# A change to a kernel

A Trainium2 kernel in Tile for eight cores. Each change is traced through the code before it is run; then its result is given, and at the end why.

## The inputs

From the reference program:

~~~python
kernel_name = 'mk_macaron_d1_jaxref_r4_6d1dfb'
~~~

The reference program's inputs, by name, type and shape, before any split over the cores:

~~~text
L0_attn_x: bfloat16 [4, 1024, 256]
L0_attn_proj_w: bfloat16 [2, 256, 1024]
L0_attn_proj_b: bfloat16 [2, 1024]
L0_attn_reto_w: bfloat16 [2, 256, 256]
L0_attn_reto_b: bfloat16 [2, 256]
L0_attn_ln1_g: bfloat16 [2, 256]
L0_attn_ln1_b: bfloat16 [2, 256]
L0_attn_ln2_g: bfloat16 [2, 256]
L0_attn_ln2_b: bfloat16 [2, 256]
L0_attn_ffn1_w: bfloat16 [2, 256, 1024]
L0_attn_ffn1_b: bfloat16 [2, 1024]
L0_attn_ffn2_w: bfloat16 [2, 1024, 256]
L0_attn_ffn2_b: bfloat16 [2, 256]
L0_attn_lnf_g: bfloat16 [256]
L0_attn_lnf_b: bfloat16 [256]
L0_ffn_router_w: bfloat16 [256, 16]
L0_ffn_router_bias: bfloat16 [16]
L0_ffn_expert_gate_w: bfloat16 [15, 256, 128]
L0_ffn_expert_up_w: bfloat16 [15, 256, 128]
L0_ffn_expert_down_w: bfloat16 [15, 128, 256]
L0_ffn_conv_w: bfloat16 [128, 256, 3]
L0_ffn_shared_up_w: bfloat16 [256, 128]
L0_ffn_shared_down_w: bfloat16 [128, 256]
~~~

## The kernel

This version passes the check below.

~~~python
import numpy as np
import concourse.bass as bass
import concourse.tile as tile
from concourse import mybir
from concourse.libnrt import PhysicalAddress, get_dma_mask_from_physical, logical_to_physical_core_id
F32 = mybir.dt.float32
BF = mybir.dt.bfloat16
F16 = mybir.dt.float16
ACT = mybir.ActivationFunctionType
ALU = mybir.AluOpType
AX = mybir.AxisListType
EPS = 1e-5
NE = 15
T = 256
NB = 3
DVE_EVERY = 2
AHEAD = 200
GROUP = [list(range(8))]
def input_shard_spec():
    return {"L0_attn_x": (("core_a", "core_b"), None, None)}
def _consts():
    head = np.arange(256) // 16
    gam = 1.0 - 2.0 ** (-5.0 - head.astype(np.float64))
    n = np.arange(T)
    def chan(a):
        return a.reshape(2, 128, -1).transpose(1, 0, 2).reshape(128, -1)
    gq = chan(gam[:, None] ** (n[None, :] - 128.0))
    gk = chan(gam[:, None] ** (128.0 - n[None, :]))
    g = np.concatenate([gq, gk], 1).astype(np.float32)
    p = np.arange(128)
    blk = (p[:, None] // 16 == p[None, :] // 16).astype(np.float64)
    pm = ((p[:, None] % 32) // 16 == (np.arange(32)[None, :] // 16)).astype(np.float64)
    ev = ((p // 16) % 2 == 0).astype(np.float64)[:, None]
    f = np.concatenate([ev, 1 - ev, pm, blk], 1).astype(np.float32)
    sel = np.zeros((16, NE, 128))
    for e in range(NE):
        sel[e, e, :] = 1.0
    sel = sel.reshape(16, NE * 128).astype(np.float16)
    r = np.zeros((2, 128, 12), np.float32)
    g256 = chan((gam ** 256)[:, None])
    for par in range(2):
        r[par, :, 0:2] = g256 if par else 0.0
        r[par, :, 2:4] = g256 ** 3 if par else g256
        r[par, :, 4:6] = g256 ** 2
        r[par, :, 6:8] = g256 if par else 0.0
        r[par, :, 8] = par
        r[par, :, 9] = 1 - par
        r[par, :, 10] = par
        r[par, :, 11] = 1.0
        r[par, 0:2, 11] = par
    return g, f, sel, r.reshape(2 * 128, 12)
def kernel(tc, ins, outs):
    nc = tc.nc
    g_np, f_np, s_np, r_np = _consts()
    g_d = nc.inline_tensor(g_np, name="c_g")
    f_d = nc.inline_tensor(f_np, name="c_f")
    s_d = nc.inline_tensor(s_np, name="c_s")
    r_d = nc.inline_tensor(r_np, name="c_r")
    x_d = ins["L0_attn_x"][0]
    out = outs[0]
    with (
        tc.sbuf_pool(name="const", bufs=1) as cp,
        tc.sbuf_pool(name="wts", bufs=1) as wp,
        tc.sbuf_pool(name="act", bufs=1) as ap,
        tc.sbuf_pool(name="work", bufs=3) as wk,
        tc.sbuf_pool(name="small", bufs=3) as sm,
        tc.psum_pool(name="ps", bufs=4) as ps,
    ):
        body = tc.block(name="body", schedule_with_timeline_sim=True)
        body.__enter__()
        vpid = nc.vector.partition_id()
        partner = (vpid // 2) * 2 + (1 - vpid % 2)
        dum = cp.tile([1, 2], F32, name="dum")
        nc.vector.memset(dum[:], 0.0)
        nc.scalar.activation(dum[:], dum[:], ACT.Silu)
        xb = [ap.tile([128, 2, 256], BF, name=f"xb{s}") for s in range(2)]
        xq = ap.tile([128, 2, 2, 256], BF, name="xq", tag="gathered1_B")
        nc.sync.dma_start(xq[:], x_d[0:2 * T, :].rearrange("(q t p) d -> p q t d", p=128, t=2))
        cf = cp.tile([128, f_np.shape[1]], F32, name="cf")
        nhalf = cp.tile([128, 4], F32, name="nhalf")[:]
        nc.gpsimd.memset(nhalf, -0.5)
        def on_diagonal(dt, name, op=ALU.is_equal):
            t = cp.tile([128, 128], dt, name=name)
            nc.gpsimd.memset(t[:], 1.0)
            nc.gpsimd.affine_select(t[:], t[:], pattern=[[1, 128]], compare_op=op, fill=0.0, base=0, channel_multiplier=-1)
            return t[:]
        ident32 = on_diagonal(F32, "ident32")
        ident = on_diagonal(F16, "ident")
        par = nc.sync.partition_id() % 2
        rw = wp.tile([128, 2, 16], BF, name="rw")
        nc.scalar.dma_start(rw[:], ins["L0_ffn_router_w"][:, :].rearrange("(p j) e -> p j e", j=2))
        xh = ap.tile([4, 256], BF, name="xh")
        nc.vector.tensor_copy(xb[0][:], xq[:, bass.ds(vpid % 2, 1), :, :].rearrange("p q t d -> p (q t) d"))
        nc.scalar.dma_start(xh[0:2, :], x_d[T - 2:T, :])
        gw = wp.tile([128, NE, 2, 128], BF, name="gw")
        uw = wp.tile([128, NE, 2, 128], BF, name="uw")
        dw = wp.tile([128, NE, 256], BF, name="dw")
        def load_experts(e0, e1):
            es = slice(e0, e1)
            nc.sync.dma_start(gw[:, es], ins["L0_ffn_expert_gate_w"][es].rearrange("e (p j) i -> p e j i", j=2))
            nc.sync.dma_start(uw[:, es], ins["L0_ffn_expert_up_w"][es].rearrange("e (p j) i -> p e j i", j=2))
            nc.sync.dma_start(dw[:, es], ins["L0_ffn_expert_down_w"][es].rearrange("e i h -> i e h"))
        load_experts(0, 2)
        rb = wp.tile([128, 16], BF, name="rb")
        nc.scalar.dma_start(rb[:], ins["L0_ffn_router_bias"][:].partition_broadcast(128))
        sel = cp.tile([16, NE, 128], F16, name="sel")
        nc.scalar.dma_start(sel[:], s_d[:, :].rearrange("p (e m) -> p e m", m=128))
        load_experts(2, 4)
        nc.sync.dma_start(xb[1][:], x_d[bass.ds(par * T + 2 * T, T), :].rearrange("(t p) d -> p t d", p=128))
        nc.sync.dma_start(xh[2:4, :], x_d[bass.ds(par * T + 2 * T - 2, 2), :])
        load_experts(4, 7)
        load_experts(7, 11)
        load_experts(11, 15)
        fac = cp.tile([128, 12], F32, name="fac")
        nc.sync.dma_start(fac[:], r_d[bass.ds(par * 128, 128), :])
        cw = ap.tile([128, 768], BF, name="cw", tag="gathered0_B")
        nc.sync.dma_start(cw[:], ins["L0_ffn_conv_w"][:, :, :].rearrange("i h k -> i (h k)"))
        suw = wp.tile([128, 2, 128], BF, name="suw")
        nc.sync.dma_start(suw[:], ins["L0_ffn_shared_up_w"][:, :].rearrange("(p j) i -> p j i", j=2))
        sdw = wp.tile([128, 256], BF, name="sdw")
        nc.sync.dma_start(sdw[:], ins["L0_ffn_shared_down_w"][:, :])
        ev = cf[:, 0:1]
        od = cf[:, 1:2]
        pmask = cf[:, 2:34]
        blk = cf[:, 34:162]
        vec = cp.tile([52, 128], BF, name="vec")
        row = 0
        vrow = {}
        for nm in ("ln1_g", "ln1_b", "ln2_g", "ln2_b"):
            nc.sync.dma_start(vec[row:row + 4, :], ins["L0_attn_" + nm][:, :].rearrange("l (j p) -> (l j) p", p=128))
            vrow[nm] = row
            row += 4
        for nm in ("proj_b", "ffn1_b"):
            nc.sync.dma_start(vec[row:row + 16, :], ins["L0_attn_" + nm][:, :].rearrange("l (j p) -> (l j) p", p=128))
            vrow[nm] = row
            row += 16
        nvec = row
        gg = cp.tile([128, 2, 2, T], F32, name="gg")
        nc.sync.dma_start(gg[:], g_d[:, :].rearrange("p (a j n) -> p a j n", a=2, j=2))
        nc.sync.dma_start(cf[:], f_d[:, :])
        pw, ow, f1w, f2w = [], [], [], []
        frow = cp.tile([128, 2 * 256], BF, name="frow")
        nc.vector.memset(frow[:], 0.0)
        for l in range(2):
            t = wp.tile([128, 2, 1024], BF, name=f"pw{l}")
            nc.sync.dma_start(t[:], ins["L0_attn_proj_w"][l].rearrange("(j p) n -> p j n", p=128))
            pw.append(t)
            nc.sync.dma_start(frow[0:1, l * 256:l * 256 + 256], ins["L0_attn_proj_b"][l:l + 1, 512:768])
            t = wp.tile([128, 2, 256], BF, name=f"ow{l}")
            nc.sync.dma_start(t[:], ins["L0_attn_reto_w"][l].rearrange("(j p) n -> p j n", p=128))
            ow.append(t)
            t = wp.tile([128, 2, 1024], BF, name=f"f1w{l}")
            nc.sync.dma_start(t[:], ins["L0_attn_ffn1_w"][l].rearrange("(j p) n -> p j n", p=128))
            f1w.append(t)
            t = wp.tile([128, 8, 256], BF, name=f"f2w{l}")
            nc.sync.dma_start(t[:], ins["L0_attn_ffn2_w"][l].rearrange("(j p) n -> p j n", p=128))
            f2w.append(t)
        obias = cp.tile([128, 4, 256], BF, name="obias")
        for l in range(2):
            nc.sync.dma_start(obias[:, 2 * l], ins["L0_attn_reto_b"][l:l + 1, :].rearrange("o d -> (o d)").partition_broadcast(128))
            nc.sync.dma_start(obias[:, 2 * l + 1], ins["L0_attn_ffn2_b"][l:l + 1, :].rearrange("o d -> (o d)").partition_broadcast(128))
        lnf = cp.tile([128, 2, 256], BF, name="lnf")
        nc.sync.dma_start(lnf[:, 0], ins["L0_attn_lnf_g"][:].partition_broadcast(128))
        nc.sync.dma_start(lnf[:, 1], ins["L0_attn_lnf_b"][:].partition_broadcast(128))
        identb = on_diagonal(BF, "identb")
        caus = on_diagonal(F16, "caus", ALU.is_ge)
        ones = cp.tile([128, 128], BF, name="ones")
        nc.vector.memset(ones[:], 0.0)
        nc.vector.memset(ones[0:1, :], 1.0)
        vpads = []
        for s in range(2):
            v = ap.tile([128, 2, 8, 64], F16, name=f"vpad{s}")
            nc.vector.memset(v[:], 0.0)
            vpads.append(v)
        cwT = wp.tile([128, 3, 2, 128], BF, name="cwT")
        vecT = cp.tile([128, nvec], F32, name="vecT")
        hbx = cp.tile([128, 16], F32, name="hbx")
        def prep_conv():
            for k in range(3):
                for j in range(2):
                    pt = ps.tile([128, 8, 128], BF, name="ptc", tag="accB", bufs=1)[:, 0]
                    nc.tensor.transpose(pt, cw[:].rearrange("p (h s) -> p h s", s=6)[:, :, j * 3 + k], identb)
                    nc.scalar.copy(cwT[:, k, j], pt)
        def prep_vec():
            pv0 = ps.tile([128, 1024], BF, name="pv0", tag="accB", bufs=1)[:, 0:nvec]
            nc.tensor.transpose(pv0, vec[:nvec, :], identb[0:nvec, 0:nvec])
            nc.vector.tensor_copy(vecT[:], pv0)
            nc.vector.tensor_scalar(hbx[:], vecT[:, vrow["proj_b"]:vrow["proj_b"] + 16], 0.5, None, op0=ALU.mult)
        def behind(inst, lead):
            tc.add_manual_dep(inst.ins, lead.ins.name, mybir.DependencyInfo(mybir.DependencyClass.NoSync, mybir.DependencyReason.DATA), reason="issue order")
        table = {"now": "silu", "silu": [], "gelu": []}
        def in_turn(kind, inst):
            if kind != table["now"]:
                table["now"] = kind
                table[kind] = []
            other = table["gelu" if kind == "silu" else "silu"]
            for o in other:
                behind(inst, o)
            table[kind].append(inst)
        def col(nm, i):
            return vecT[:, vrow[nm] + i:vrow[nm] + i + 1]
        hb = {}
        tal = {}
        own = {}
        def ahead(f):
            def g(*a, **k):
                with tc.high_priority(offset=AHEAD):
                    return f(*a, **k)
            return g
        class Stream:
            def __init__(self, s):
                self.s = s
                self.n = "AB"[s]
                self.x1 = self.at([128, 2, 256], F32, "x1")
                self.y = self.at([128, 2, 256], F32, "y")
            def at(self, shape, dt, name):
                return ap.tile(shape, dt, name=f"{name}_{self.n}", tag=f"{name}_{self.n}")
            def st(self, shape, dt, name, bufs=2):
                return sm.tile(shape, dt, name=f"{name}_{self.n}", tag=f"{name}_{self.n}", bufs=bufs)
            @ahead
            def stats(self, src, twice=False):
                mv = self.st([128, 2, 2], F32, "mv")
                n = 4 if twice else 2
                rs = self.st([128, 4], F32, "rs")[:, 0:n]
                ve = self.st([128, 4], F32, "ve")[:, 0:n]
                for t in range(2):
                    st = self.st([128, 6], F32, "bst", 4)
                    nc.vector.bn_stats(st[:], src[:, t])
                    nc.vector.bn_aggr(mv[:, t], st[:])
                nc.vector.tensor_scalar(ve[:, 0:2], mv[:, :, 1], EPS, None, op0=ALU.add)
                if twice:
                    nc.vector.tensor_scalar(ve[:, 2:4], mv[:, :, 1], 1.0 + EPS, EPS * EPS, op0=ALU.mult, op1=ALU.add)
                self.last_pow = nc.gpsimd.tensor_tensor(rs, ve, nhalf[:, 0:n], op=ALU.pow)
                return mv, rs
            @ahead
            def normalise(self, dst, src, mv, rs):
                nm = self.st([128, 2], F32, "nm")
                nc.vector.scalar_tensor_tensor(nm[:], mv[:, :, 0], -1.0, rs, op0=ALU.mult, op1=ALU.mult)
                nc.vector.tensor_scalar(dst[:, 0], src[:, 0], mv[:, 0, 0:1], rs[:, 0:1], op0=ALU.subtract, op1=ALU.mult)
                nc.scalar.activation(dst[:, 1], src[:, 1], ACT.Identity, bias=nm[:, 1:2], scale=rs[:, 1:2])
            @ahead
            def to_channels(self, xn, dst, g, b):
                pt = ps.tile([128, 2, 2, T], F16, name="pt", tag="acc" + self.n, bufs=1)
                for t in range(2):
                    for j in range(2):
                        nc.tensor.transpose(pt[:, 0, j, t * 128:(t + 1) * 128], xn[:, t, j * 128:(j + 1) * 128], ident)
                nc.scalar.activation(dst[:, 0], pt[:, 0, 0], ACT.Identity, bias=b(0), scale=g(0))
                nc.vector.tensor_scalar(dst[:, 1], pt[:, 0, 1], g(1), b(1), op0=ALU.mult, op1=ALU.add)
            @ahead
            def moe_in(self, xsrc, first):
                mv, rs = self.stats(xsrc)
                self.xn = xn = self.at([128, 2, 256], F32, "xn")
                if first and self.s == 0:
                    for t in range(2):
                        nc.vector.tensor_scalar(xn[:, t], xsrc[:, t], mv[:, t, 0:1], rs[:, t:t + 1], op0=ALU.subtract, op1=ALU.mult)
                else:
                    self.normalise(xn, xsrc, mv, rs)
                self.xnT = xnT = self.at([128, 2, 2 + T], F16, "xnT")
                self.xnL = xnL = self.at([128, 2, T], BF, "xnL")
                pt = ps.tile([128, 2, T], F32, name="ptf", tag="acc" + self.n, bufs=1)
                for t in range(2):
                    for j in range(2):
                        nc.tensor.transpose(pt[:, j, t * 128:(t + 1) * 128], xn[:, t].rearrange("p (c j) -> p c j", j=2)[:, :, j], ident32)
                nc.scalar.copy(xnT[:, :, 2:2 + T], pt[:])
                nc.vector.tensor_tensor(xnL[:], pt[:], xnT[:, :, 2:2 + T], op=ALU.subtract)
            def halo_send(self):
                hin = self.st([128, 4], F16, "hin", 1)
                nc.gpsimd.tensor_copy(hin[:].rearrange("p (j k) -> p j k", j=2), self.xnT[:, :, T:T + 2])
                hall = self.at([128, 8, 4], F16, "hall")
                with tc.collective(replica_groups=GROUP, shared_outs=[hall[:]], sems=1, stream=self.n) as cc:
                    (rv,) = cc.sems
                    inc = cc.remote_dma_broadcast_einops(hall[:], hin[:], remote_sem=rv, repeat="R p f -> S p R f")
                    cc.wait_inc(rv, inc, acquire=[hall[:]])
                hb[self.s] = hall
            def halo_recv(self):
                dst = self.xnT[:, :, 0:2]
                def slot(k):
                    return hb[k][:, bass.ds(partner, 1), :].rearrange("p r (j k) -> p (r j) k", j=2)
                if self.s == 0:
                    nc.vector.tensor_scalar(dst, slot(0), fac[:, 8:9], None, op0=ALU.mult)
                else:
                    ht = self.st([128, 2, 2], F32, "ht", 1)
                    nc.vector.tensor_scalar(ht[:], slot(0), fac[:, 9:10], None, op0=ALU.mult)
                    nc.vector.scalar_tensor_tensor(dst, slot(1), fac[:, 10:11], ht[:], op0=ALU.mult, op1=ALU.add)
            @ahead
            def router(self):
                lg_ps = ps.tile([128, 16, 2, 16], F32, name="lg_ps", tag="acc" + self.n, bufs=1)[:, 0]
                for t in range(2):
                    for j in range(2):
                        ts = slice(t * 128, (t + 1) * 128)
                        for k, xs in enumerate((self.xnT[:, j, 2 + t * 128:2 + (t + 1) * 128], self.xnL[:, j, ts])):
                            mm = nc.tensor.matmul(lg_ps[:, t], xs, rw[:, j], start=(t + j + k == 0), stop=(j + k == 2), skip_group_check=True)
                            if t + j + k == 0:
                                lead = mm
                            else:
                                behind(mm, lead)
                st = self.st
                lg = st([128, 2, 16], F32, "lg", 1)
                nc.vector.tensor_tensor(lg[:], lg_ps[:], rb[:].unsqueeze(1).to_broadcast([128, 2, 16]), op=ALU.add)
                m8 = st([128, 2, 8], F32, "m8", 1)
                for t in range(2):
                    nc.vector.max(m8[:, t], lg[:, t])
                ex = st([128, 2, 16], F32, "ex", 1)
                nc.vector.tensor_tensor(ex[:], lg[:], m8[:, :, 0:1].to_broadcast([128, 2, 16]), op=ALU.subtract)
                nc.scalar.activation(ex[:], ex[:], ACT.Tanh, scale=0.5)
                dn = st([128, 2, 16], F32, "dn", 1)
                nc.vector.tensor_scalar(dn[:], ex[:], -1.0, 1.0, op0=ALU.mult, op1=ALU.add)
                nc.vector.reciprocal(dn[:], dn[:])
                self.msk = msk = st([128, 2, 16], F32, "msk", 1)
                nc.vector.tensor_tensor(msk[:], lg[:], m8[:, :, 1:2].to_broadcast([128, 2, 16]), op=ALU.is_ge)
                zz = st([128, 2], F32, "zz", 1)
                nc.vector.tensor_reduce(zz[:], dn[:], axis=AX.X, op=ALU.add)
                nc.vector.tensor_scalar(zz[:], zz[:], 8.0, 1e-6, op0=ALU.subtract, op1=ALU.mult)
                nc.vector.scalar_tensor_tensor(msk[:].rearrange("p a b -> p (a b)"), dn[:].rearrange("p a b -> p (a b)"), 0.5, msk[:].rearrange("p a b -> p (a b)"), op0=ALU.subtract, op1=ALU.mult)
                s12 = st([128, 2], F32, "s12", 1)
                nc.vector.tensor_reduce(s12[:], msk[:], axis=AX.X, op=ALU.add)
                nc.vector.tensor_tensor(s12[:], zz[:], s12[:], op=ALU.add)
                nc.vector.reciprocal(s12[:], s12[:])
                nc.vector.tensor_tensor(msk[:], msk[:], s12[:].unsqueeze(2).to_broadcast([128, 2, 16]), op=ALU.mult)
                ct_ps = ps.tile([16, 2, T], F32, name="ct_ps", tag="acc" + self.n, bufs=1)[:, 0]
                for t in range(2):
                    nc.tensor.transpose(ct_ps[:, t * 128:(t + 1) * 128], msk[:, t], ident32)
                self.cT = ct = self.at([16, T], F16, "cT")
                nc.vector.tensor_copy(ct[:], ct_ps)
                if self.pe_bc < 8:
                    dr = tc.dram_tile([16, T], F16, name=f"ctd_{self.n}_{self.first}")
                    nc.sync.dma_start(dr[:], ct[:])
                    self.bc = self.at([128, NE + 1, T], F16, "big")
                    for e0 in range(0, NE, 5):
                        self.last_bc = nc.sync.dma_start(self.bc[:, e0:e0 + 5], dr[e0:e0 + 5, :].rearrange("e n -> (e n)").partition_broadcast(128).rearrange("p (e n) -> p e n", e=5))
            def gate_up(self, q):
                xnT = self.xnT
                gp = ps.tile([128, 2, T], F32, name="gp", tag=self.tag(), bufs=NB)
                up = ps.tile([128, 2, T], F32, name="up", tag=self.tag(), bufs=NB)
                for i in range(2):
                    e = 2 * q + i
                    if e < NE:
                        for j in range(2):
                            nc.tensor.matmul(gp[:, i], gw[:, e, j], xnT[:, j, 2:2 + T], start=(j == 0), stop=(j == 1), skip_group_check=True)
                        for j in range(2):
                            nc.tensor.matmul(up[:, i], uw[:, e, j], xnT[:, j, 2:2 + T], start=(j == 0), stop=(j == 1), skip_group_check=True)
                    else:
                        for m in range(6):
                            k, j = m // 2, m % 2
                            nc.tensor.matmul(gp[:, i], cwT[:, k, j], xnT[:, j, k:k + T], start=(m == 0), stop=(m == 5), skip_group_check=True)
                        for j in range(2):
                            nc.tensor.matmul(up[:, i], suw[:, j], xnT[:, j, 2:2 + T], start=(j == 0), stop=(j == 1), skip_group_check=True)
                sg = wk.tile([128, 2, T], self.sdt, name="sg", tag="sg" + self.n, bufs=2)
                in_turn("silu", nc.scalar.activation(sg[:], gp[:], ACT.Silu))
                h1 = wk.tile([128, 2, T], self.mdt, name="h1", tag="h1" + self.n, bufs=4 if self.s == 0 else 7)
                if self.s == 0 and not self.first:
                    uc = wk.tile([128, 2, T], F16, name="uc", tag="uc", bufs=2)
                    nc.scalar.copy(uc[:], up[:])
                    up = uc
                nc.vector.tensor_tensor(h1[:], up[:], sg[:], op=ALU.mult)
                return h1
            def down(self, q, h1, late=False):
                h2 = wk.tile([128, 2, T], F16, name="h2", tag="h2" + self.n)
                full = 2 * q + 1 < NE
                if q < self.pe_bc:
                    bc = ps.tile([128, 2, T], F32, name="bc", tag=self.tag(), bufs=NB)
                    for i in range(2 if full else 1):
                        nc.tensor.matmul(bc[:, i], sel[:, 2 * q + i], self.cT[:], start=True, stop=True, skip_group_check=True)
                else:
                    bc = self.bc[:, 2 * q:2 * q + 2]
                if full:
                    eng = nc.gpsimd if q in self.pool_q else nc.vector
                    eng.tensor_tensor(h2[:], bc[:, :], h1[:], op=ALU.mult)
                else:
                    nc.vector.tensor_tensor(h2[:, 0], bc[:, 0], h1[:, 0], op=ALU.mult)
                    nc.vector.tensor_copy(h2[:, 1], h1[:, 1])
                if late:
                    return h2
                for t in range(2):
                    self.add_up(q, h2, t)
            def add_up(self, q, h2, t):
                for i in range(2):
                    e = 2 * q + i
                    mm = nc.tensor.matmul(self.acc[:, t], h2[:, i, t * 128:(t + 1) * 128], dw[:, e] if e < NE else sdw[:], start=(e == 0 and t == 0), stop=(e == NE), skip_group_check=True)
                    if e == 0 and t == 0:
                        self.lead = mm
                    else:
                        behind(mm, self.lead)
            def residual(self, res):
                hc = self.st([128, 2], F32, "hc", 1)
                nc.gpsimd.tensor_scalar(hc[:], self.msk[:, :, 15], 0.5, None, op0=ALU.mult)
                self.r = r = self.at([128, 2, 256], F32, "r")
                for t in range(2):
                    nc.scalar.activation(r[:, t], self.xn[:, t], ACT.Identity, scale=hc[:, t:t + 1])
                    nc.gpsimd.tensor_tensor(r[:, t], r[:, t], res[:, t], op=ALU.add)
            def moe_out(self, dst):
                for t in range(2):
                    nc.vector.scalar_tensor_tensor(dst[:, t], self.acc[:, t], 0.5, self.r[:, t], op0=ALU.mult, op1=ALU.add)
            def tag(self):
                self.turn += 1
                alone = self.both and (self.first or not alive[0])
                return "mm" + ("AB"[self.turn % 2] if alone else self.n)
            def moe(self, xsrc, dst, first, pe_bc, mid=None):
                self.pe_bc = pe_bc
                self.first = first
                self.mdt = F16
                self.sdt = F32 if first else F16
                self.turn = 0
                self.pool_q = (1, 3, 5) if first and self.s == 1 else ()
                self.both = (self.s == 0) == first
                if not (first and self.s == 1):
                    self.moe_in(xsrc, first)
                if not first:
                    self.halo_send()
                yield
                h1s = {}
                self.router()
                self.acc = ps.tile([128, 2, 256], F32, name="acc", tag="acc" + self.n, bufs=1)
                for q in range(3):
                    h1s[q] = self.gate_up(q)
                    yield
                for q in range(3, 8):
                    if q == 5:
                        self.residual(xsrc)
                    if q == 3 and mid:
                        mid()
                    if q == 7 and not first:
                        self.halo_recv()
                    h1s[q] = self.gate_up(q)
                    self.down(q - 3, h1s[q - 3])
                    yield
                if dst is None:
                    h2s = {}
                    for q in range(5, 8):
                        h2s[q] = self.down(q, h1s[q], late=True)
                    for t in range(2):
                        for q in range(5, 8):
                            self.add_up(q, h2s[q], t)
                        nc.vector.scalar_tensor_tensor(self.ob[t][:], self.acc[:, t], 0.5, self.r[:, t], op0=ALU.mult, op1=ALU.add)
                    return
                for q in range(5, 8):
                    self.down(q, h1s[q])
                    yield
                self.moe_out(dst)
            def biased(self, i, at):
                yb = self.at([128, 2, 256], F32, "yb")
                for t in range(2):
                    behind(nc.gpsimd.tensor_tensor(yb[:, t], self.y[:, t], obias[:, i], op=ALU.add), at)
                return yb
            def attn(self, l):
                s, at, st, y = self.s, self.at, self.st, self.y
                lnx = at([128, 2, 256], F16, "lnx")
                lnT = at([128, 2, T], F16, "lnT")
                if l == 0:
                    mv, rs = self.stats(self.x1, twice=True)
                    self.normalise(lnx, self.x1, mv, rs[:, 2:4])
                    for t in range(2):
                        nc.vector.tensor_scalar(y[:, t], self.x1[:, t], mv[:, t, 0:1], rs[:, t:t + 1], op0=ALU.subtract, op1=ALU.mult)
                else:
                    mv, rs = self.stats(y)
                    self.normalise(lnx, y, mv, rs)
                rb_at = self.last_pow
                self.to_channels(lnx, lnT, lambda j: col("ln1_g", 2 * l + j), lambda j: col("ln1_b", 2 * l + j))
                yield
                kT = at([128, 2, T], F16, "kT")
                qT = at([128, 2, T], F16, "qT")
                qeo = at([128, 2, 2, T], F16, "qeo")
                ktok = at([128, 2, 256], F16, "ktok")
                gate = at([128, 2, T], F16, "gate")
                vpad = vpads[s]
                def projT(m0):
                    pp = ps.tile([128, 2, T], F32, name="pp", tag="mm" + self.n, bufs=NB)
                    for i in range(2):
                        for j in range(2):
                            nc.tensor.matmul(pp[:, i], pw[l][:, j, (m0 + i) * 128:(m0 + i + 1) * 128], lnT[:, j], start=(j == 0), stop=(j == 1), skip_group_check=True)
                    return pp
                pp = projT(2)
                for j in range(2):
                    nc.vector.scalar_tensor_tensor(kT[:, j], pp[:, j], col("proj_b", 8 * l + 2 + j), gg[:, 1, j], op0=ALU.add, op1=ALU.mult)
                pvv = ps.tile([128, 2, 256], F32, name="pvv", tag="mm" + self.n, bufs=NB)
                for t in range(2):
                    for j in range(2):
                        nc.tensor.matmul(pvv[:, t], lnT[:, j, t * 128:(t + 1) * 128], pw[l][:, j, 512:768], start=(j == 0), stop=False, skip_group_check=True)
                    nc.tensor.matmul(pvv[:, t], ones[:], frow[:, l * 256:l * 256 + 256], start=False, stop=True, skip_group_check=True)
                for t in range(2):
                    vsrc = pvv[:, t].rearrange("p (a i d) -> p a i d", a=8, i=2)
                    for i in range(2):
                        nc.scalar.copy(vpad[:, t, :, i * 48:i * 48 + 16], vsrc[:, :, i])
                pt = ps.tile([128, 2, 2, 256], F16, name="ptk", tag="acc" + self.n, bufs=1)[:, 0]
                for t in range(2):
                    for j in range(2):
                        nc.tensor.transpose(pt[:, t, j * 128:(j + 1) * 128], kT[:, j, t * 128:(t + 1) * 128], ident)
                nc.vector.tensor_copy(ktok[:], pt)
                us = ps.tile([128, 4, 2, 2, 32], F32, name="us", tag="acc" + self.n, bufs=1)[:, 0]
                lead = [None] * 4
                for t in range(2):
                    for u in range(t, 2):
                        for j in range(2):
                            for g in range(4):
                                cs = slice(j * 128 + g * 32, j * 128 + g * 32 + 32)
                                vv = vpad[:, t, j * 4 + g].rearrange("p (i d) -> p i d", i=4)[:, 0::3, :]
                                mm = nc.tensor.matmul(us[g * 32:(g + 1) * 32, u, j], ktok[:, t, cs], vv, start=lead[g] is None, stop=True, skip_group_check=True)
                                if lead[g] is None:
                                    lead[g] = mm
                                else:
                                    behind(mm, lead[g])
                rst = at([128, 2, 2, 32], F32, f"rst{l}")
                nc.vector.tensor_tensor(rst[:].rearrange("p t j c -> p (t j) c"), us.rearrange("p t j c -> p (t j) c"), pmask.unsqueeze(1).to_broadcast([128, 4, 32]), op=ALU.mult)
                own[l, s] = rst
                tall = at([128, 8, 64], F32, f"tall{l}")
                with tc.collective(replica_groups=GROUP, shared_outs=[tall[:]], sems=1, stream=self.n) as cc:
                    (rv,) = cc.sems
                    inc = cc.remote_dma_broadcast_einops(tall[:], rst[:, 1].rearrange("p a b -> p (a b)"), remote_sem=rv, repeat="R p f -> S p R f")
                    cc.wait_inc(rv, inc, acquire=[tall[:]])
                tal[l, s] = tall
                yield
                pp = projT(0)
                for j in range(2):
                    nc.vector.scalar_tensor_tensor(qT[:, j], pp[:, j], col("proj_b", 8 * l + j), gg[:, 0, j], op0=ALU.add, op1=ALU.mult)
                nc.vector.tensor_scalar(qeo[:, :, 0], qT[:], ev, None, op0=ALU.mult)
                nc.vector.tensor_scalar(qeo[:, :, 1], qT[:], od, None, op0=ALU.mult)
                def expand(src, name):
                    dst = at([128, 2, 128], F16, name)
                    for j in range(2):
                        nc.vector.tensor_tensor(dst[:, j].rearrange("p (a c) -> p a c", a=4), src[:, j:j + 1].to_broadcast([128, 4, 32]), blk.rearrange("p (a c) -> p a c", a=4), op=ALU.mult)
                    return dst
                ublk = expand(rst[:, 0], "ublk")
                yield
                ret = ps.tile([128, 2, T], F32, name="ret", tag="acc" + self.n, bufs=1)
                first = nc.tensor.matmul(ret[:, 0, 128:256], ublk[:, 0], qT[:, 0, 128:256], start=True, stop=False, skip_group_check=True)
                behind(nc.tensor.matmul(ret[:, 1, 128:256], ublk[:, 1], qT[:, 1, 128:256], start=False, stop=False, skip_group_check=True), first)
                for c in range(2):
                    yield
                    cs = slice(c * 128, (c + 1) * 128)
                    ssb = []
                    for g in range(4):
                        sp = ps.tile([128, 2, 2, 128], F32, name="sp", tag="mm" + self.n, bufs=NB)
                        gs = slice(g * 32, (g + 1) * 32)
                        for j in range(2):
                            last_sp = nc.tensor.matmul(sp[:, j], kT[gs, j, cs], qeo[gs, j, :, cs], start=(j == 0), stop=True, skip_group_check=True)
                        sb = wk.tile([128, 4, 128], F16, name="sb", tag="sb" + self.n, bufs=5)
                        if g % DVE_EVERY == 0:
                            nc.vector.tensor_tensor(sb[:], sp[:].rearrange("p a b n -> p (a b) n"), caus.unsqueeze(1).to_broadcast([128, 4, 128]), op=ALU.mult)
                        else:
                            nc.scalar.copy(sb[:], sp[:].rearrange("p a b n -> p (a b) n"))
                            nc.gpsimd.affine_select(sb[:], sb[:], pattern=[[0, 4], [1, 128]], compare_op=ALU.is_ge, fill=0.0, base=0, channel_multiplier=-1)
                        ssb.append(sb)
                    for g in range(4):
                        for j in range(2):
                            for v in range(2):
                                mm = nc.tensor.matmul(ret[g * 32:(g + 1) * 32, j, cs], vpad[:, c, j * 4 + g, v * 32:(v + 1) * 32], ssb[g][:, j * 2 + v], start=False, stop=False, skip_group_check=True)
                                behind(mm, first)
                                behind(mm, last_sp)
                yield
                pp = projT(6)
                xo = wk.tile([128, 2, T], F32, name="xo", tag="xo" + self.n, bufs=1)
                th = wk.tile([128, 2, T], F32, name="th", tag="th" + self.n, bufs=1)
                for j in range(2):
                    hb_j = hbx[:, 8 * l + 6 + j:8 * l + 7 + j]
                    nc.scalar.activation(th[:, j], pp[:, j], ACT.Tanh, bias=hb_j, scale=0.5)
                    nc.scalar.activation(xo[:, j], pp[:, j], ACT.Identity, bias=hb_j, scale=0.5)
                nc.vector.scalar_tensor_tensor(gate[:], th[:], 1.0, xo[:], op0=ALU.add, op1=ALU.mult)
                yield
                sin = st([128, 2, 32], F32, "sin", 1)
                def slot(k):
                    return tal[l, k][:, bass.ds(partner, 1), :].rearrange("p r f -> p (r f)")
                for j in range(2):
                    js = slice(j * 32, (j + 1) * 32)
                    if s == 0:
                        nc.vector.tensor_scalar(sin[:, j], slot(0)[:, js], fac[:, j:j + 1], None, op0=ALU.mult)
                    else:
                        nc.vector.tensor_scalar(sin[:, j], own[l, 0][:, 1, j], fac[:, 4 + j:5 + j], None, op0=ALU.mult)
                        nc.vector.scalar_tensor_tensor(sin[:, j], slot(0)[:, js], fac[:, 2 + j:3 + j], sin[:, j], op0=ALU.mult, op1=ALU.add)
                        nc.vector.scalar_tensor_tensor(sin[:, j], slot(1)[:, js], fac[:, 6 + j:7 + j], sin[:, j], op0=ALU.mult, op1=ALU.add)
                tblk = expand(sin, "tblk")
                for j in range(2):
                    behind(nc.tensor.matmul(ret[:, j], tblk[:, j], qT[:, j], start=False, stop=True, skip_group_check=True), first)
                yield
                retg = at([128, 2, T], F16, "retg")
                nc.vector.tensor_tensor(retg[:], ret[:], gate[:], op=ALU.mult)
                yb = self.biased(2 * l, rb_at)
                po = ps.tile([128, 2, 256], F32, name="po", tag="mm" + self.n, bufs=NB)
                for t in range(2):
                    for j in range(2):
                        nc.tensor.matmul(po[:, t], retg[:, j, t * 128:(t + 1) * 128], ow[l][:, j], start=(j == 0), stop=(j == 1), skip_group_check=True)
                for t in range(2):
                    nc.vector.tensor_tensor(y[:, t], yb[:, t], po[:, t], op=ALU.add)
                yield
                mv, rs = self.stats(y)
                lnx2 = at([128, 2, 256], F16, "lnx")
                self.normalise(lnx2, y, mv, rs)
                lnT2 = at([128, 2, T], F16, "lnT")
                self.to_channels(lnx2, lnT2, lambda j: col("ln2_g", 2 * l + j), lambda j: col("ln2_b", 2 * l + j))
                yield
                hT = at([128, 8, T], F16, "big")
                for m in range(0, 8, 2):
                    pp = ps.tile([128, 2, T], F32, name="pf", tag="mm" + self.n, bufs=NB)
                    for i in range(2):
                        for j in range(2):
                            nc.tensor.matmul(pp[:, i], f1w[l][:, j, (m + i) * 128:(m + i + 1) * 128], lnT2[:, j], start=(j == 0), stop=(j == 1), skip_group_check=True)
                    for i in range(2):
                        in_turn("gelu", nc.scalar.activation(hT[:, m + i], pp[:, i], ACT.Gelu, bias=col("ffn1_b", 8 * l + m + i)))
                yield
                yb = self.biased(2 * l + 1, self.last_pow)
                po = ps.tile([128, 2, 256], F32, name="po2", tag="acc" + self.n, bufs=1)
                for m in range(8):
                    for t in range(2):
                        mm = nc.tensor.matmul(po[:, t], hT[:, m, t * 128:(t + 1) * 128], f2w[l][:, m], start=(m == 0 and t == 0), stop=(m == 7), skip_group_check=True)
                        if m == 0 and t == 0:
                            lead = mm
                        else:
                            behind(mm, lead)
                with tc.high_priority(offset=AHEAD):
                    for t in range(2):
                        nc.vector.tensor_tensor(y[:, t], yb[:, t], po[:, t], op=ALU.add)
            @ahead
            def final_ln(self):
                x1, y = self.x1, self.y
                for t in range(2):
                    nc.gpsimd.tensor_tensor(x1[:, t], x1[:, t], lnf[:, 1], op=ALU.add)
                mv, rs = self.stats(y)
                z = self.at([128, 2, 256], F32, "xn")
                for t in range(2):
                    nc.vector.scalar_tensor_tensor(z[:, t], y[:, t], mv[:, t, 0:1], lnf[:, 0], op0=ALU.subtract, op1=ALU.mult)
                for t in range(2):
                    nc.vector.scalar_tensor_tensor(x1[:, t], z[:, t], rs[:, t:t + 1], x1[:, t], op0=ALU.mult, op1=ALU.add)
            def send_out(self):
                s = self.s
                every = self.at([128, 8, 512], BF, "big")
                with tc.collective(replica_groups=GROUP, shared_outs=[every[:]], sems=1, stream=self.n) as cc:
                    (rv,) = cc.sems
                    inc = cc.remote_dma_broadcast_einops(every[:], self.ob[:].rearrange("p t d -> p (t d)"), remote_sem=rv, repeat="R p f -> S p R f")
                    cc.wait_inc(rv, inc, acquire=[every[:]])
                for b in range(4):
                    eng = nc.sync if b % 2 == 0 else nc.scalar
                    st_ = eng.dma_start(
                        out[b, s * 512:(s + 1) * 512, :].rearrange("(h p) d -> p h d", p=128),
                        every[:, 2 * b:2 * b + 2].rearrange("p r (t d) -> p (r t) d", t=2),
                    )
                    if s == 0 and eng is nc.sync:
                        behind(st_, B.last_bc)
        A, B = Stream(0), Stream(1)
        alive = [True, True]
        def halos():
            st = sm.tile([4, 6], F32, name="hst", bufs=1)
            mv = sm.tile([4, 2], F32, name="hmv", bufs=1)
            nc.vector.bn_stats(st[:], xh[:])
            nc.vector.bn_aggr(mv[:], st[:])
            rs = sm.tile([4, 2], F32, name="hrs", bufs=1)
            nc.gpsimd.tensor_scalar(rs[:, 0:1], mv[:, 1:2], EPS, None, op0=ALU.add)
            nc.gpsimd.tensor_tensor(rs[:, 1:2], rs[:, 0:1], nhalf[0:4, 0:1], op=ALU.pow)
            nc.gpsimd.tensor_tensor(rs[:, 1:2], rs[:, 1:2], fac[0:4, 11:12], op=ALU.mult)
            xhn = sm.tile([4, 256], F16, name="xhn", bufs=1)
            nc.vector.tensor_scalar(xhn[:], xh[:], mv[:, 0:1], rs[:, 1:2], op0=ALU.subtract, op1=ALU.mult)
            pt = ps.tile([128, 128, 2, 4], F16, name="pth", tag="accB", bufs=1)[:, 0]
            for j in range(2):
                nc.tensor.transpose(pt[:, j], xhn[:].rearrange("p (c j) -> p c j", j=2)[:, :, j], ident[0:4, 0:4])
            nc.vector.tensor_copy(A.xnT[:, :, 0:2], pt[:, :, 0:2])
            nc.vector.tensor_copy(B.xnT[:, :, 0:2], pt[:, :, 2:4])
        def mid():
            B.moe_in(xb[1], True)
            halos()
            prep_conv()
            prep_vec()
        A.ob = A.at([128, 2, 256], BF, "ob")
        B.ob = [B.at([128, 256], BF, f"ob{t}") for t in range(2)]
        gathered = [B.at([128, 8, 256], BF, f"gathered{t}") for t in range(2)]
        def run(S):
            s = S.s
            yield from S.moe(xb[s], S.x1, True, 8 if s == 0 else 0, mid if s == 0 else None)
            for l in range(2):
                yield from S.attn(l)
            if s == 0:
                for t in range(2):
                    behind(nc.gpsimd.memset(gathered[t][:], 0.0), A.last_pow)
            S.final_ln()
            yield from S.moe(S.x1, S.ob[:] if s == 0 else None, False, 0 if s == 0 else 4)
            if s == 0:
                S.send_out()
        gens = [run(A), run(B)]
        steps = [0, 0]
        def step(i):
            if alive[i]:
                alive[i] = next(gens[i], "end") != "end"
                steps[i] += 1
        def until(i, n):
            while alive[i] and steps[i] < n:
                step(i)
        until(0, 7)
        while steps[0] < 35:
            step(0)
            step(1)
        until(1, 34)
        until(0, 35)
        while any(alive):
            step(0)
            step(1)
        body.__exit__(None, None, None)
        with tc.collective(replica_groups=GROUP, shared_outs=[g[:] for g in gathered], sems=2, stream="B") as cc:
            for arm in tc.SwitchCoreId([mybir.EngineType.Pool], n=512):
                rank = arm.logical % 8
                phys = [logical_to_physical_core_id(arm.logical - rank + r, arm.node_id_4) for r in range(8)]
                masks = [get_dma_mask_from_physical(p, phys[0]) for p in phys]
                to = PhysicalAddress.from_phys(phys[0], node_id=arm.node_id_4)
                if rank:
                    for t in range(2):
                        cc.remote_dma(gathered[t][:, rank], B.ob[t][:], remote_sem=cc.sems[t], pid=to.pnc, routing_id=to.rid, dma_engine_mask=masks[rank])
                else:
                    cc.wait_entry_barrier(synchronizes=[g[:] for g in gathered])
                    for t in range(2):
                        cc.wait_inc(cc.sems[t], sum(bin(m).count("1") for m in masks[1:]), acquire=[gathered[t][:]])
        def rows(b0, b1, h0, h1, t):
            o = out[b0:b1, 512:1024, :].rearrange("b (h t p) d -> p b h t d", h=2, t=2)
            return o[:, :, h0:h1, t]
        for t in range(2):
            nc.scalar.dma_start(out=rows(0, 1, 0, 1, t)[:, 0, 0], in_=B.ob[t][:])
        for t in range(2):
            g = gathered[t][:].rearrange("p (b h) d -> p b h d", h=2)
            nc.scalar.dma_start(out=rows(0, 1, 1, 2, t)[:, 0, 0], in_=g[:, 0, 1])
            for b in range(1, 4):
                nc.sync.dma_start(out=rows(b, b + 1, 0, 2, t)[:, 0], in_=g[:, b])
~~~

## The check

Each version is built for the chip and then run in the instruction-level simulator with its race detector on. The run must end, and the outputs must be finite and agree with the reference within bounds. A version can fail by a data race, a semaphore race, a deadlock, NaN or inf, wrong values, a read of memory that it has not written, or a refusal by the build. The simulator fills memory that was never written with NaN and refuses most reads of bytes that still belong to an earlier tile. Tile gives a tile its slot at its first write; tiles of one tag take their slots in the order in which the code first writes them, while other ready work may be reordered; a deadlock over slots is found when the kernel is built. The race detector takes semaphore waits and drains, with what follows from them, as order. Queue order serves between TensorE's matmuls and transposes, except in the row-tile case below; on another engine it does not order a compute instruction's write after an earlier compute instruction's read, whatever the distance. It also counts as data races, when nothing orders them, two engines on one PSUM bank and 32-partition quadrant, reads included; two matmuls from different row tiles of one tiling mode into one bank and quadrant; and two Pool instructions in which different Q7 cores both read or both write the same 16 partitions, the cores being counted from each operand's start partition. A wait on an engine's compute instruction covers its earlier compute instructions. Most reads of SBUF or PSUM bytes last written under another tensor's name are refused, padding included.

## Change 1, to the kernel above

~~~diff
--- before.py
+++ after.py
@@ -347,7 +347,8 @@
                             nc.tensor.matmul(up[:, i], suw[:, j], xnT[:, j, 2:2 + T], start=(j == 0), stop=(j == 1), skip_group_check=True)
                 sg = wk.tile([128, 2, T], self.sdt, name="sg", tag="sg" + self.n, bufs=2)
                 in_turn("silu", nc.scalar.activation(sg[:], gp[:], ACT.Silu))
-                h1 = wk.tile([128, 2, T], self.mdt, name="h1", tag="h1" + self.n, bufs=4 if self.s == 0 else 7)
+                dee = self.s == 1 and not self.first and 4 <= q < 7
+                h1 = wk.tile([128, 2, T], self.mdt, name="h1", tag="h1Z" if dee else "h1" + self.n, bufs=3 if dee else 4)
                 if self.s == 0 and not self.first:
                     uc = wk.tile([128, 2, T], F16, name="uc", tag="uc", bufs=2)
                     nc.scalar.copy(uc[:], up[:])
@@ -355,7 +356,7 @@
                 nc.vector.tensor_tensor(h1[:], up[:], sg[:], op=ALU.mult)
                 return h1
             def down(self, q, h1, late=False):
-                h2 = wk.tile([128, 2, T], F16, name="h2", tag="h2" + self.n)
+                h2 = wk.tile([128, 2, T], F16, name="h2", tag="h2" + self.n, bufs=5 if self.s else 3)
                 full = 2 * q + 1 < NE
                 if q < self.pe_bc:
                     bc = ps.tile([128, 2, T], F32, name="bc", tag=self.tag(), bufs=NB)
@@ -411,10 +412,11 @@
                 h1s = {}
                 self.router()
                 self.acc = ps.tile([128, 2, 256], F32, name="acc", tag="acc" + self.n, bufs=1)
-                for q in range(3):
+                late = 5 if dst is None else 3
+                for q in range(late):
                     h1s[q] = self.gate_up(q)
                     yield
-                for q in range(3, 8):
+                for q in range(late, 8):
                     if q == 5:
                         self.residual(xsrc)
                     if q == 3 and mid:
@@ -422,18 +424,18 @@
                     if q == 7 and not first:
                         self.halo_recv()
                     h1s[q] = self.gate_up(q)
-                    self.down(q - 3, h1s[q - 3])
+                    self.down(q - late, h1s[q - late])
                     yield
                 if dst is None:
                     h2s = {}
-                    for q in range(5, 8):
+                    for q in range(8 - late, 8):
                         h2s[q] = self.down(q, h1s[q], late=True)
                     for t in range(2):
-                        for q in range(5, 8):
+                        for q in range(8 - late, 8):
                             self.add_up(q, h2s[q], t)
                         nc.vector.scalar_tensor_tensor(self.ob[t][:], self.acc[:, t], 0.5, self.r[:, t], op0=ALU.mult, op1=ALU.add)
                     return
-                for q in range(5, 8):
+                for q in range(8 - late, 8):
                     self.down(q, h1s[q])
                     yield
                 self.moe_out(dst)
@@ -669,7 +671,7 @@
                 for t in range(2):
                     behind(nc.gpsimd.memset(gathered[t][:], 0.0), A.last_pow)
             S.final_ln()
-            yield from S.moe(S.x1, S.ob[:] if s == 0 else None, False, 0 if s == 0 else 4)
+            yield from S.moe(S.x1, S.ob[:] if s == 0 else None, False, 0 if s == 0 else 3)
             if s == 0:
                 S.send_out()
         gens = [run(A), run(B)]
~~~

### Trace

1. The diff, hunk by hunk.
   - `gate_up`: in stream B's second MoE, the `h1` tiles of q 4, 5, 6 move to a new tag `h1Z` with 3 slots. The rest of B uses `h1B` with 4 slots instead of 7. `h1A` keeps 4.
   - `down`: the `h2` tag gets 5 slots for B and 3 for A; both had the pool default of 3.
   - `moe`: `late` is 5 when `dst is None`, else 3. It replaces the constant in the first loop, the main loop, `self.down(q - late, ...)` and the three tail ranges.
   - `run`: B's second call passes `pe_bc` 3 instead of 4.

2. Which calls take `late` 5? A's first call has `dst` = `S.x1`, B's first also, and A's second has `S.ob[:]`. Only B's second passes None. The other three keep ranges 0..2, 3..7 and 5..7, with `q - 3`, so their code order is unchanged.
   B's second runs `gate_up` for 0..4, then trips 5, 6, 7 with downs 0, 1, 2, then the late tail with downs 3..7. Every q gets one `gate_up` and one `down`.

3. Do hooks tied to q still fire? `if q == 5: self.residual(xsrc)` is met on the first main trip, so `self.r` is set before the tail reads `self.r[:, t]`. `if q == 7 and not first: self.halo_recv()` comes before `gate_up(7)`, whose conv taps read `xnT[:, j, k:k + T]`; that order holds. `q == 3 and mid` would be skipped at `late` 5, but `mid` is passed only by A's first call, where `late` is 3. No hook is lost.

4. Does the step count change? B's second yields 1 + 3 + 5 = 9 times before, and 1 + 5 + 3 = 9 now. `gate_up(q)` stays in the same numbered step for each q. The loops over `steps` and the order in which `in_turn` sees Silu and Gelu are therefore the same.

5. `h1` slots in B's first MoE, now 4. Trips: q0, q1, q2 fill three slots, q3 the fourth, then `down(0)` reads q0. At q4 the fifth tile takes q0's slot, whose last reader was already traced. q7 takes q3's slot after `down(3)`, traced at trip 6. In the tail, q5, q6, q7 are live. At most four are live, so the smaller count holds. Some of these readers are Pool's (`pool_q` = (1, 3, 5)); Tile's release depends on all accessors, so the DVE write of the new tile waits for Pool's read too.

6. `h1` slots in B's second MoE. q0..q3 fill `h1B`; q4 goes to `h1Z`. Trip 5: q5 to `h1Z`, `down(0)`. Trip 6: q6 to `h1Z`, `down(1)`. Trip 7: q7 needs a fifth `h1B` slot, and q0 and q1 have been consumed. The tail holds q3 and q7 in `h1B` and q4, q5, q6 in `h1Z`: no slot overflows. Could `"h1Z" if dee else "h1" + self.n` parse wrongly? The sum binds before the conditional, so A gets `h1A` and B `h1B`. Each tag has one constant `bufs`.

7. `h2` slots. Downs 0, 1, 2 use three of five `h2B` slots, each followed by its own `add_up`. Late downs 3 and 4 take the remaining two or freed ones, and 5, 6, 7 take those of 0, 1, 2, whose matmuls were traced before. The five late tiles 3..7 are live together until `add_up`, exactly the five slots. With the old 3 this would have been a build deadlock; the new count closes it.

8. Does a PSUM order cycle appear? Trip 5 traces gp5, up5, bc0, then gp6. bc0 needs `cT` and a slot; slots free when Silu reads gp and the `h1` product reads up. h1(7) waits on down(0), which waits on bc0, and bc0 precedes gp7 in its tag's order. If A is finished, tags alternate by `turn`: gp5 B, up5 A, bc0 B, gp6 A, up6 B, bc1 A. Each tag has 3 slots, and a trip's releases depend only on earlier traced work. No wait points forward.

9. `pe_bc` 3: q3 now reads `self.bc[:, 6:8]` instead of PSUM. Who writes it? The router's `if self.pe_bc < 8` still runs, and its loop e0 = 0, 5, 10 loads rows 0..14 from `dr`, which `ct` filled. Entries 6 and 7 come with e0 = 5. For q7, only `bc[:, 0]`, entry 14, is read. Entry 15 is unwritten and unread. The product is two fp16 SBUF inputs at partition 0 on VectorE, legal. `sel[:, 2*q+i]` for q 0..2 stays in range.

10. Accumulation in `self.acc`. `start` is set only for e == 0 and t == 0, traced in `down(0)`; every other matmul has `behind(mm, self.lead)`. The Trainium skill's PSUM page says `first_mm` clears bits over the whole bank, so one start is what both halves need: t = 1 finds clear bits and overwrites. `down(0..2)` add both t halves for e 0..5; the tail adds e 6..15 for each t. Sixteen terms per half, none repeated. DVE reads `acc[:, 0]` while PE goes on to `acc[:, 1]` in that bank; both are one tile, and Tile serialises a same-bank pair of engines.

11. Space. `h1` for B stays at 4 + 3 = 7 KiB per partition; `h2B` adds 2 x 1,024 B. In bytes: const 14,880; weights 52,320; act 14,848 shared plus 2 x 37,472 = 89,792; work 8,192 + 11,264 + 2,048 + 8,192 + 10,240 + 8,192 = 48,128; small about 3,360. The sum is about 208,480. The Trainium skill's SBUF page gives 224 KiB less 16 KiB, about 208 KiB = 212,992. Some 4,500 B remain, so the build has room, though not much.

12. Weighing. The riskiest new access is the group of five late `h2` tiles read together by the tail's `add_up`, closed by `bufs=5 if self.s else 3`; next comes h1(7) on q0's slot, closed by `down(0)` at trip 5. The remaining doubt is the narrow space margin and a rescheduled body. The forecast is that the version passes.

Verdict before the run: it passes the check (chance of passing: 88 in 100).

### Result

The version passed the check.

## Why change 1 passed

A near version deadlocked:

~~~text
concourse.bass_interp.DeadlockException: Deadlock detected!
Tile h2_2448 (needed by I-2449, InstTensorTensor from kernel.py::368) is waiting for a slot of tag 'h2B' of pool 'work' (bufs=3); all of that tag's slots are held by h2_2442, h2_2444, h2_2446.
If the tiles on a line above must be live at the same time, raise bufs= for their tag or give some of them another tag.
Core 0, ins I-2451, InstTensorTensor from kernel.py::370 deadlocked waiting for instruction I-2449, InstTensorTensor from kernel.py::368 to start in instruction I-2451
[cut]
~~~

From that version to this one:

~~~diff
--- before.py
+++ after.py
@@ -348,5 +348,6 @@
                 sg = wk.tile([128, 2, T], self.sdt, name="sg", tag="sg" + self.n, bufs=2)
                 in_turn("silu", nc.scalar.activation(sg[:], gp[:], ACT.Silu))
-                h1 = wk.tile([128, 2, T], self.mdt, name="h1", tag="h1" + self.n, bufs=4 if self.s == 0 else 7)
+                dee = self.s == 1 and not self.first and 4 <= q < 7
+                h1 = wk.tile([128, 2, T], self.mdt, name="h1", tag="h1Z" if dee else "h1" + self.n, bufs=3 if dee else 4)
                 if self.s == 0 and not self.first:
                     uc = wk.tile([128, 2, T], F16, name="uc", tag="uc", bufs=2)
@@ -356,5 +357,5 @@
                 return h1
             def down(self, q, h1, late=False):
-                h2 = wk.tile([128, 2, T], F16, name="h2", tag="h2" + self.n)
+                h2 = wk.tile([128, 2, T], F16, name="h2", tag="h2" + self.n, bufs=5 if self.s else 3)
                 full = 2 * q + 1 < NE
                 if q < self.pe_bc:
~~~

The easiest place to break is the late tail of B's second MoE. With `late` at 5, `h2s[q] = self.down(q, h1s[q], late=True)` runs for q 3 to 7 and returns before any `add_up`, and the matmuls that release these tiles are traced only afterwards. The tail's matmuls go through all five for t = 0 before those for t = 1 read the first again, so five `h2B` tiles are live together.

`bufs=5 if self.s else 3` gives B exactly five slots. The starting kernel deferred only q 5, 6 and 7, which fitted the pool's default of three.

The near version kept three, and its message says so: `h2_2448` waits for a slot of `h2B` (bufs=3), all held by `h2_2442`, `h2_2444` and `h2_2446`. I-2451 is the multiply of the branch that only q 7 takes, and it waits behind I-2449. The holders are therefore likely q 3, 4 and 5, and the waiter q 6. The rule, tiles live at once need that many slots, is in the message.

The `h1` hunk is not what cures this: the near version already had seven `h1B` slots. It splits them 4 + 3 and stays safe, since q 7 reuses the slot of q 0, which `down(0)` reads at trip 5. In the first MoE at most four are live. Curing `h2B` alone was not run.

The trace in hindsight. Step 7 decided it: it counted five late tiles 3..7 against `bufs=5 if self.s else 3` and foresaw the deadlock with three slots, which the near version's message shows.

Recounted: 9 yields before and after; 16 accumulation terms per half; `turn` 11 at gp5, which gives tag B if A is finished, as step 8 supposes; by the step counts A ends at its step 47, after B's step 44, so A is still alive and all of B's second-MoE tiles with a `self.tag()` tag are `mmB`; space 14,880 + 52,320 + 89,792 + 48,128 + 3,328 = 208,448 B, leaving about 4,400 of about 212,800.

The pass settles the doubts of step 12: the space sufficed and the rescheduled body ran clean in the simulator. It settles nothing about a chip.

To carry over. When a change defers the consumers of more tiles of one tag past a loop, count the tiles that must be written before the first of them can have its last read, and compare that with the tag's `bufs`, here five `h2B` tiles against five slots.
